# A change to a kernel

A Trainium2 kernel in raw Bass. Each change is traced through the code before it is run; then its result is given, and at the end why.

## The inputs

From the reference program:

~~~python
kernel_name = 'mk_lm_tower_d2_tok_ids256_r4_b534eb'
~~~

The reference program's inputs, by name, type and shape:

~~~text
x: int32 [16, 256]
itok_BS_0_63: int32 [16, 256]
L0_tok_move_table: float32 [250, 128]
L0_tok_pp_table: float32 [256, 32]
L0_tok_W: float32 [64, 160]
L0_tok_b: float32 [64]
L0_attn_Wk1: float32 [64, 64]
L0_attn_bk1: float32 [64]
L0_attn_Wk2: float32 [64, 64]
L0_attn_bk2: float32 [64]
L0_attn_Wq1: float32 [64, 64]
L0_attn_bq1: float32 [64]
L0_attn_Wq2: float32 [64, 64]
L0_attn_bq2: float32 [64]
L0_attn_Wv: float32 [64, 64]
L0_attn_bv: float32 [64]
L0_attn_ln_w: float32 [64]
L0_attn_ln_b: float32 [64]
L0_attn_Wo: float32 [64, 64]
L0_attn_bo: float32 [64]
L0_ffn_Wr: float32 [64, 8]
L0_ffn_br: float32 [8]
L0_ffn_ln_g: float32 [8, 64]
L0_ffn_ln_b: float32 [8, 64]
L0_ffn_W1: float32 [8, 64, 256]
L0_ffn_b1: float32 [8, 256]
L0_ffn_W2: float32 [8, 256, 64]
L0_ffn_b2: float32 [8, 64]
L1_attn_Wq: float32 [4, 64, 64]
L1_attn_Wk: float32 [4, 64, 64]
L1_attn_Wv: float32 [4, 64, 64]
L1_attn_Wo: float32 [4, 64, 64]
L1_attn_bo: float32 [4, 64]
L1_attn_ln1_g: float32 [4, 64]
L1_attn_ln1_b: float32 [4, 64]
L1_attn_W1: float32 [4, 64, 256]
L1_attn_b1: float32 [4, 256]
L1_attn_W2: float32 [4, 256, 64]
L1_attn_b2: float32 [4, 64]
L1_attn_ln2_g: float32 [4, 64]
L1_attn_ln2_b: float32 [4, 64]
L1_ffn_Wg: float32 [8, 64]
L1_ffn_bg: float32 [8]
L1_ffn_W1: float32 [8, 256, 64]
L1_ffn_b1: float32 [8, 256]
L1_ffn_W2: float32 [8, 64, 256]
L1_ffn_b2: float32 [8, 64]
~~~

## The kernel

This version passes the check below. Parts that the changes do not touch are left out, as marked.

~~~python
from contextlib import ExitStack
import concourse.bass as bass
from concourse import mybir
ALU = mybir.AluOpType
ACT = mybir.ActivationFunctionType
F32 = mybir.dt.float32
BF16 = mybir.dt.bfloat16
I32 = mybir.dt.int32
AX_X = mybir.AxisListType.X
P = 128
D = 64
S = 256
B = 16
G = 4
U = 2
GC = 512
# ... lines 17 to 19 left out
HID = 256
LAYERS = 4
DH = 8
EPS = 1e-5
PHASES = 64
MAGIC = 0x5F1FFFF9
NEWTON_A, NEWTON_B = 0.703952253, 2.38924456
# ... lines 27 to 33 stand in the diff
        self.count = [0] * 8
        self.at = {}
    def add(self, key, bank):
        self.at[key] = (bank, self.count[bank])
        self.count[bank] += 1
def plan_psum():
# ... lines 40 to 65 left out
    for g in range(G):
        plan.add(("v0", g), g % 2)
        for h in range(2):
            for jb in range(2):
                plan.add(("score", g, h, jb), 2 + 2 * h + jb)
        if 1 <= g < 3:
            plan.add(("ret", g - 1), 6 + (g - 1) % 2)
    for what, g, b in (("ret", 2, 6), ("xt", 0, 0), ("xt", 1, 7), ("o0", 0, 0), ("o0", 1, 7), ("ret", 3, 1),
                       ("xt", 2, 6), ("xt", 3, 7), ("o0", 2, 0), ("o0", 3, 1)):
        plan.add(("xt", 1, g) if what == "xt" else (what, g), b)
    def prepare(m, u, banks):
# ... lines 77 to 80 left out
        for n, key in enumerate(keys):
            plan.add(key, banks[n % len(banks)])
    def moe(m):
        prepare(m, 0, (5, 6, 7))
        plan.at["before experts", m] = list(plan.count)
# ... lines 86 to 89 left out
    plan.at["before L1"] = list(plan.count)
    moe(1)
    return plan.at
PAIRS = E // 2
STEPS = G * E
class Step:
    def __init__(self, m, u, pair, n):
        self.m, self.n, self.s, self.g = m, n, n // 2, 2 * u + n % 2
        self.ring = n % 2
        self.e = 2 * pair + self.s
        self.t = 2 * PAIRS * 4 * m + PAIRS * 4 * u + 4 * pair + n
        self.first = self.t < 2
        self.very_first = self.t == 0
# ... lines 103 to 111 stand in the diff
    def __init__(self, n):
        self.n, self.done = n, n + 1
        self.g, self.layer = n % G, n // G
        self.ring = n % 2
        self.last = self.layer == LAYERS - 1
def job_at(t, stage):
    return Job(t - stage) if 0 <= t - stage < JOBS else None
def bank_before(t, what, nth=1):
    at = [n for n, (w, _, _, k) in enumerate(BEAT) if w == what and k == nth][0]
    for back in range(1, 4 * len(BEAT)):
        ago, n = divmod(at - back, len(BEAT))
        name, stage, bank, k = BEAT[n]
        m = t + ago - stage
        if bank == BEAT[at][2] and 0 <= m < JOBS:
            return name, PER_JOB[name] * m + k
    return None, 0
class Chain:
    def __init__(self, eng, sem):
        self.eng, self.sem, self.n = eng, sem, 0
    def __call__(self, ins):
        ins.then_inc(self.sem, 1)
        self.n += 1
        return ins
    def settle(self):
        self.eng.wait_ge(self.sem, self.n)
def lm_tower(nc, a, out):
    use = plan_psum()
    ctx = ExitStack()
    with ctx:
        def sb(name, shape, dt=F32):
            return ctx.enter_context(nc.sbuf_tensor(name, shape, dt))
# ... lines 143 to 149 stand in the diff
        Cen = sb("Cen", [P, G * GC])
        Rest = sb("Rest", [P, G * GC])
        XT = sb("XT", [P, G * GC])
        mom = sb("mom", [P, G * E, 3])
        stat = sb("stat", [P, 4, G * E])
        Ph = sb("Ph", [P, G, 4 * GC])
# ... lines 156 to 158 left out
        Gk = sb("Gk", [P, 2, 2, GC])
        ff = Gk[:, :, :, :].rearrange("p a b c -> p (a b c)")[:, 0:LAYERS * (HID + P)].rearrange(
            "p (l c) -> p l c", l=LAYERS)
        Turn = Rest
        Sc = sb("Sc", [P, 2, 4, 384])
        Vt = sb("Vt", [P, G, GC])
        Hd = sb("Hd", [P, 2, 2, 2, GC])
        XE = Ph[:, 3, :]
        Acc = Rest
        w1all = Hd[0:D, :, :, :, :].rearrange("p a b c d -> p (a b c d)")[:, 0:E * HID]
        Tmp = sb("Tmp", [P, GC])
        Wb = sb("Wb", [P, 2, GC])
        Yt = Wb
        Qe = Ph[:, 0, :].rearrange("p (n c) -> p n c", n=G)
# ... lines 173 to 180 stand in the diff
        rt = sb("rt", [P, 8, UT])
        comb = sb("comb", [P, 16, 16])
        combr = sb("combr", [P, 16, 16])
        comb3 = sb("comb3", [P, 16, 3, 16], BF16)
        CT = sb("CT", [P, G * GC], BF16)
        ident = sb("ident", [P, P])
        identb = sb("identb", [P, P], BF16)
# ... lines 188 to 193 stand in the diff
        epos_i = sb("epos_i", [P, UT], I32)
        epos = sb("epos", [P, UT])
        prio_i = sb("prio_i", [P, UT * E], I32)
        prio = sb("prio", [P, UT * E])
        turn = sb("turn", [P, 8])
# ... lines 199 to 201 left out
        ppT = sb("ppT", [32, S])
# ... lines 203 to 214 left out
        rows0 = rows[:, 0:2 * D].rearrange("p (n d) -> p n d", n=2)
        bdg = sb("bdg", [P, 2, 2 * E])
        rowg = rows[:, 2 * D:2 * D + 2 * E].rearrange("p (n e) -> p n e", n=2)
        b2col = sb("b2col", [P, 2, E])
        b1all = sb("b1all", [P, 2, E, 2])
# ... lines 220 to 229 stand in the diff
        psum_full = [sem(f"psum_full{b}") for b in range(8)]
# ... lines 231 to 237 stand in the diff
        l1_means = [sem(f"l1_means{w}") for w in range(2)]
        centred = [sem(f"centred{w}") for w in range(2)]
        normed = [sem(f"normed{w}") for w in range(2)]
        w1m_in = [sem(f"w1m_in{m}") for m in range(2)]
        w2m_in = [sem(f"w2m_in{m}") for m in range(2)]
        out_done = sem("out_done")
        zeros_ready, consts_ready, ident_ready = sem("zeros_ready"), sem("consts_ready"), sem("ident_ready")
        pool_step, dve_step, act_step = sem("pool_step"), sem("dve_step"), sem("act_step")
        iota_ready, b1all_in, select_ready = sem("iota_ready"), sem("b1all_in"), sem("select_ready")
        tables_ready, onehot_ready = sem("tables_ready"), sem("onehot_ready")
        tab_lhs_ready = sem("tab_lhs_ready")
        means_ready, cen_ready, xn_ready = sem("means_ready"), sem("cen_ready"), sem("xn_ready")
        frac_ready, cs_ready, hx_ready = sem("frac_ready"), sem("cs_ready"), sem("hx_ready")
        gap_ready, tanh_ready = sem("gap_ready"), sem("tanh_ready")
        w1_scaled, comb_ready, b1_in = sem("w1_scaled"), sem("comb_ready"), sem("b1_in")
        up_made, up_read = sem("up_made"), sem("up_read")
# ... lines 254 to 259 stand in the diff
            eng.wait_ge(psum_full[b], n + 1)
        def taken(eng, key):
            b, n = use[key]
            eng.wait_ge(psum_free[b], n + 1)
        def bank_free(key):
# ... lines 265 to 267 left out
            return bank[b]
        def made(ins, key):
            ins.then_inc(psum_full[use[key][0]], 1)
        def read(ins, key):
            ins.then_inc(psum_free[use[key][0]], 1)
        def ps(key):
# ... lines 274 to 279 stand in the diff
        def l1_taken(eng, what, job):
            n = PER_JOB[what]
            eng.wait_ge(l1_read[what], n * job.n + n)
        def l1_reused(eng, what, job):
            if job.n >= 2:
                eng.wait_ge(l1_made[what], PER_JOB[what] * (job.n - 1))
# ... lines 286 to 290 left out
        def gslice(g):
            return slice(g * GC, (g + 1) * GC)
        def gsl(t, g):
            return t[:, gslice(g)]
        def usl(t, u):
            return t[:, u * UC:(u + 1) * UC].rearrange("p (t d) -> p t d", d=D)
        def tiles(t, g):
            return gsl(t, g).rearrange("p (t d) -> p t d", d=D)
        def row(ap, n=E):
            return ap.unsqueeze(1).broadcast_to([P, n, D])
        def wide(ap, n, d=D):
            return ap.unsqueeze(2).broadcast_to([P, n, d])
        @block.sync
        def _(sp):
            sp.dma_start(mtT[:, :], a["move_tableT"]).then_inc(tab_in, 16)
            sp.dma_start(tokW[:, :], a["tok_WT"][0:P, :]).then_inc(tab_in, 16)
            sp.dma_start(ppW[:, :], a["tok_WT"][P:P + 32, :]).then_inc(tab_in, 16)
            sp.dma_start(ppT[:, :], a["pp_tableT"]).then_inc(tab_in, 16)
            sp.dma_start(tokb[0:96, :], a["tok_b"].partition_broadcast(96)).then_inc(tab_in, 16)
            for g in range(G):
                sl = slice(g * UC, (g + 1) * UC)
                sp.dma_start(tok_i[:, sl], a["x"][sl].partition_broadcast(P)).then_inc(tok_in[g], 16)
                sp.dma_start(pp_i[0:96, sl], a["itok"][sl].partition_broadcast(96)).then_inc(tok_in[g], 16)
            def expert_weights(m):
                src = a[f"w1e{m}"].rearrange("e p c -> p e c")
                sp.dma_start(w1m[:, :, 0:HID + (m == 0)], src).then_inc(w1m_in[m], 16)
                sp.dma_start(w2m[:, :, :], a[f"w2e{m}"].rearrange("e p c -> p e c")).then_inc(w2m_in[m], 16)
# ... lines 318 to 329 stand in the diff
            for layer in range(LAYERS):
                sp.dma_start(ff[:, layer, HID:HID + P].rearrange("p (c d) -> p c d", c=2),
                             a["l1_W2"][layer].rearrange("(c p) d -> p c d", c=2)).then_inc(l1w_in, 16)
            sp.wait_ge(up_made, 4 * STEPS)
            sp.wait_ge(down_made, STEPS)
            expert_weights(1)
            for g in range(G):
                taken(sp, ("at", 1, g))
                for h in range(2):
                    for jb in range(2):
                        dst = out[4 * g + 2 * h + jb].rearrange("(j p) d -> p j d", p=P)
                        src = gsl(Hs, g).rearrange("p (b j k d) -> p b j k d", b=2, j=2, k=2)[:, jb, :, h, :]
                        sp.dma_start(dst, src).then_inc(out_done, 16)
            sp.wait_ge(out_done, 16 * B)
        @block.gpsimd
        def _(pool):
            step = Chain(pool, pool_step)
            gp = nc.gpsimd
            step(gp.iota(iota_i[:, :], [[0, 1]], base=0, channel_multiplier=1))
            step(gp.iota(epos_i[:, :], [[0, 4], [P, 2], [0, 2]], base=1, channel_multiplier=1))
            step(gp.iota(prio_i[:, :], [[0, UT], [-1, E]], base=E, channel_multiplier=0))
            step.settle()
            step(gp.tensor_copy(epos[:, :], epos_i[:, :]))
            step(gp.tensor_copy(prio[:, :], prio_i[:, :]))
            gp.tensor_copy(iota_f[:, 0:1], iota_i[:, :]).then_inc(iota_ready, 1)
            gp.memset(bd0[:, :, :], 0.0)
            gp.memset(bdg[:, :, :], 0.0)
            gp.memset(w_enc1[:, :, :], 0.0)
            gp.memset(w_enc2[:, :, :], 0.0)
            gp.memset(onescol[:, :], 1.0).then_inc(zeros_ready, 1)
            step(gp.memset(ident[:, :], 0.0))
            step(gp.memset(select[:, :, :], 0.0))
            step(gp.memset(headmask[:, :], 1.0))
            step(gp.memset(causal[:, :], 1.0))
            step.settle()
            gp.affine_select(out=ident[:, :], in_=ident[:, :], compare_op=ALU.not_equal, fill=1.0, base=0,
                             pattern=[[-1, P]], channel_multiplier=1).then_inc(ident_ready, 1)
            hm = headmask[:, :].rearrange("p (b c) -> p b c", c=DH)
            step(gp.affine_select(out=hm, in_=hm, compare_op=ALU.is_ge, fill=0.0, base=0,
                                  pattern=[[-DH, P // DH], [0, DH]], channel_multiplier=1))
            step.settle()
            step(gp.affine_select(out=hm, in_=hm, compare_op=ALU.is_ge, fill=0.0, base=DH - 1,
                                  pattern=[[DH, P // DH], [0, DH]], channel_multiplier=-1))
            for c in (0, 2):
# ... lines 374 to 381 stand in the diff
            gp.tensor_copy(identb[:, :], ident[:, :]).then_inc(consts_ready, 1)
            for part in range(3):
                sel = select[:, :, :].rearrange("p e (h d) -> p e h d", h=2)
                ins = gp.affine_select(out=sel, in_=sel, compare_op=ALU.not_equal, fill=1.0, base=-16 * part,
                                       pattern=[[-1, E], [-E, 2], [0, D]], channel_multiplier=1)
# ... lines 387 to 392 left out
            for u in range(U):
                pool.wait_ge(xn_ready, ln_count(0, u))
                step(gp.tensor_tensor(usl(Hs, u), usl(Hs, u), usl(Xs, u), ALU.add))
                step.settle()
                gp.tensor_tensor(usl(Hs, u), usl(Hs, u), row(rows0[:, 1, :], UT), ALU.add).then_inc(hx_ready, 1)
        @block.scalar
        def _(act):
            ac = nc.scalar
# ... lines 401 to 403 left out
            for h in range(2):
                hs = slice(h * D, (h + 1) * D)
                act.dma_start(w_enc1[hs, h, :], a["enc1"]).then_inc(enc_in, 16)
                act.dma_start(w_enc2[hs, h, :], a["enc2"][h]).then_inc(enc_in, 16)
                act.dma_start(bd0[hs, :, hs], a["Wvo"]).then_inc(enc_in, 16)
                act.dma_start(bdg[hs, :, h * E:(h + 1) * E], a["gates"]).then_inc(enc_in, 16)
# ... lines 410 to 413 left out
            act.dma_start(rows1[:, :, :, :].rearrange("p l w d -> p (l w d)"),
                          a["l1_rows"].partition_broadcast(P)).then_inc(l1_in, 16)
            for h in range(2):
                act.dma_start(b2c[h * D:(h + 1) * D, :],
                              a["l1_rows"].rearrange("(l w d) -> d l w", l=LAYERS, w=2)[:, :, 1]).then_inc(l1_in, 16)
            def xt_out(t, g):
                key = ("xt", t, g)
                full(act, key)
                if t == 0:
                    read(ac.copy(gsl(XT, g), ps(key)[:, :]), key)
                else:
                    read(ac.activation(gsl(XT, g), ps(key)[:, :], ACT.Identity, scale=v_ln0[:, 0:1],
                                       bias=v_ln0[:, 1:2]), key)
            def embed_out(g):
                full(act, ("embed", g))
                read(ac.copy(gsl(XT, g), ps(("embed", g))[:, :]), ("embed", g))
            embed_out(0)
            for g in range(G):
# ... lines 432 to 434 left out
                read(ac.copy(gsl(Hs, g), ps(("rows", g))[:, :]), ("rows", g))
                act.wait_ge(w1m_in[0], 16)
                for e in (2 * g, 2 * g + 1):
                    ac.activation(w1m[:, e, 0:HID], w1m[:, e, 0:HID], ACT.Copy,
                                  scale=w1m[:, e, HID:HID + 1]).then_inc(w1_scaled, 1)
            def gelus(u):
                for g in (2 * u, 2 * u + 1):
                    for h in range(2):
# ... lines 443 to 445 left out
                        read(ac.activation(Gk[:, g % 2, h, :], ps(("enc1", g, h))[:, :], ACT.Gelu,
                                           bias=v_b1[:, 0:1]), ("enc1", g, h))
            def tanhs(g):
                for kind in range(2):
                    for h in range(2):
# ... lines 451 to 453 left out
                        read(ac.activation(Ph[:, g, n * GC:(n + 1) * GC], ps(key)[:, :], ACT.Tanh,
# ... lines 455 to 460 left out
            xt_out(0, 2)
            xt_out(0, 3)
            tanhs(1)
            gelus(1)
# ... lines 465 to 475 stand in the diff
            for g in range(G):
                act.wait_ge(frac_ready, g + 1)
                ac.activation(Ph[:, g, :], Ph[:, g, :], ACT.Sin, scale=TWO_PI).then_inc(cs_ready, 1)
                if g >= 2:
# ... lines 480 to 486 left out
            def turned_out(m, g):
                key = ("xm", m, g)
                full(act, key)
                read(ac.copy(gsl(XT, g), ps(key)[:, :]), key)
            def tanh_gap(m, u):
                act.wait_ge(gap_ready, 2 * m + u + 1)
                ac.activation(rt[:, 6 + u, :], rt[:, 4 + u, :], ACT.Tanh, scale=0.5).then_inc(tanh_ready, 1)
            def operand_out(g):
                key = ("xe", 0, g)
                full(act, key)
                read(ac.copy(gsl(XE, g), ps(key)[:, :]), key)
            def weights_out(m, u):
                key = ("ct", m, u)
                full(act, key)
                read(ac.copy(CT[0:48, u * UC:(u + 1) * UC], ps(key)[0:48, :].bitcast(BF16)), key)
# ... lines 502 to 508 left out
            def experts(m):
                func = ACT.Gelu if m == 0 else ACT.Relu
                def hidden(st):
                    for k in range(4):
                        act.wait_ge(up_made, 4 * st.t + k + 1)
                        ac.activation(Hd[:, st.ring, k // 2, k % 2, :], bank[k][:, :], func,
# ... lines 515 to 518 left out
                    ac.copy(Wb[:, st.ring, :], bank[6][:, :]).then_inc(wb_read, 1)
# ... lines 520 to 536 left out
            scale = float(DH) ** -0.25
            def copy_out(what, job, dst):
                l1_full(act, what, job)
                ac.copy(dst, l1_bank(what)[:, :]).then_inc(l1_read[what], 1)
            def rows_out(what, job, n):
# ... lines 542 to 547 stand in the diff
                for jb in range(2):
                    c = slice(jb * S, (jb + 1) * S)
                    ins = ac.activation(Ke[:, g, c], l1_bank("k")[:, c], ACT.Exp, scale=scale,
# ... lines 551 to 557 stand in the diff
                for nth in range(1, 5):
                    l1_full(act, "fup", job, nth)
                    hc, h = (nth - 1) // 2, (nth - 1) % 2
                    ac.activation(Hd[:, job.ring, hc, h, :], l1_bank("fup", nth)[:, :], ACT.Gelu,
                                  bias=lvecs[:, job.layer, 4 + hc:5 + hc]).then_inc(l1_read["fup"], 1)
            def down_out(job):
                l1_reused(act, "yt", job)
                l1_full(act, "fdown", job)
                ac.activation(Yt[:, job.ring, :], l1_bank("fdown")[:, :], ACT.Identity,
                              bias=b2c[:, job.layer:job.layer + 1]).then_inc(l1_read["fdown"], 1)
            def beat(t):
                now, last, feed = job_at(t, 0), job_at(t, 1), job_at(t, 2)
                if now:
                    rows_out("xa", now, 0)
                if feed:
                    rows_out("xf", feed, 2)
                if last:
                    l1_reused(act, "o", last)
                    copy_out("qt", last, Qf[:, last.ring, :])
                if now:
                    keys_exp(now)
# ... lines 579 to 585 stand in the diff
                if feed:
                    down_out(feed)
            for t in range(BEATS):
                beat(t)
                if t == JOBS + 1:
# ... lines 591 to 596 left out
        def _(dve):
# ... lines 598 to 607 left out
            step(ve.tensor_tensor(turn[:, 4:5], turn[:, 3:4], iota_f[:, 0:1], ALU.subtract))
# ... lines 609 to 614 left out
            for part in range(3):
                step(ve.tensor_copy(ppR[:, part, 0:1], ppT[:, 0:1]))
                step(ve.tensor_tensor(ppR[:, part, 1:9], ppT[:, 31:249:31], ppT[:, 0:218:31], ALU.subtract))
                ins = ve.tensor_tensor(ppR[:, part, 9:10], ppT[:, 255:256], ppT[:, 248:249], ALU.subtract)
# ... lines 619 to 621 left out
            for n, rows in enumerate((P, 122)):
# ... lines 623 to 627 left out
                step(ve.tensor_tensor(tf[0:rows, 1, :], tf[0:rows, 0, :], tabs[0:rows, n, 0, :], ALU.subtract))
# ... lines 629 to 631 left out
                step(ve.tensor_tensor(tabs[0:rows, n, 2, :], tf[0:rows, 1, :], tabs[0:rows, n, 1, :], ALU.subtract))
# ... lines 633 to 642 left out
            step(ve.tensor_tensor(tf[0:96, 1, :], tf[0:96, 0, :], pptab[0:96, :], ALU.subtract))
# ... lines 644 to 647 left out
            ve.tensor_tensor(pptab[64:96, :], tf[64:96, 1, :], ppmid[64:96, :], ALU.subtract).then_inc(tables_ready, 1)
            def one_hot(g):
# ... lines 650 to 652 left out
                sl = slice(g * UC, (g + 1) * UC)
# ... lines 654 to 707 left out
            def layernorm(k, u, src, dst, eps=EPS):
# ... lines 709 to 711 left out
                ve.tensor_tensor(usl(Cen, u), usl(src, u), wide(mom[:, u * UT:(u + 1) * UT, 1], UT),
                                 ALU.subtract).then_inc(cen_ready, 1)
                r = inv_sqrt(u, eps)
                dve.wait_ge(cen_ready, mean_count(k, u))
                ve.tensor_tensor(usl(dst, u), usl(Cen, u), wide(r, UT), ALU.mult).then_inc(xn_ready, 1)
            def operand_norm(u):
                r = inv_sqrt_again(u)
                dve.wait_ge(xn_ready, ln_count(2, u))
                ve.tensor_tensor(usl(Xn, u), usl(Xs, u), wide(r, UT), ALU.mult).then_inc(xn_ready, 1)
# ... lines 721 to 748 left out
            for g in range(G):
# ... lines 750 to 755 left out
                ve.tensor_tensor(Ph[:, g, :], Ph[:, g, :], Turn[:, :], ALU.subtract).then_inc(frac_ready, 1)
# ... lines 757 to 812 left out
            def route_second(u):
# ... lines 814 to 817 left out
                ve.tensor_tensor(rt[:, 4 + u, :], rt[:, 0, :], rt[:, 1, :], ALU.subtract).then_inc(gap_ready, 1)
            def route_weights(m, u):
# ... lines 820 to 835 left out
                ve.tensor_tensor(comb3[:, cs, 2, :], combr[:, cs, :], comb3[:, cs, 1, :],
                                 ALU.subtract).then_inc(comb_ready, 1)
                dve.wait_ge(comb_ready, 2 * m + u + 1)
            def weigh(st):
# ... lines 840 to 846 left out
                if not st.opens:
                    ve.tensor_tensor(gsl(Acc, st.g), gsl(Acc, st.g), Tmp[:, :], ALU.add).then_inc(acc_done, 1)
                    dve.wait_ge(acc_done, st.added)
            def mixed(m, g):
                key = ("at", m, g)
                full(dve, key)
                read(ve.tensor_tensor(gsl(Hs, g), gsl(Hs, g), ps(key)[:, :], ALU.add), key)
# ... lines 854 to 860 left out
            layernorm(2, 0, Hs, Xs)
# ... lines 862 to 869 left out
            layernorm(2, 1, Hs, Xs)
# ... lines 871 to 889 left out
            layernorm(4, 0, Hs, Xs)
# ... lines 891 to 899 left out
            kstep, qstep, rstep = Chain(dve, keys_step), Chain(dve, queries_step), Chain(dve, root_step)
            def keys_max(job):
                g = job.g
                l1_full(dve, "k", job)
                kstep(ve.tensor_reduce(ksm[:, g, 0, :], l1_bank("k")[:, :].rearrange("p (b t) -> p b t", b=2),
                                       AX_X, ALU.max))
                kstep.settle()
                ve.tensor_scalar(ksm[:, g, 1, :], ksm[:, g, 0, :], -(float(DH) ** -0.25), None,
                                 ALU.mult).then_inc(negm_ready, 1)
            def keys_sum(job):
                g = job.g
                l1_taken(dve, "k", job)
                kstep(ve.reciprocal(ksm[:, g, 3, :], ksm[:, g, 2, :]))
# ... lines 913 to 926 stand in the diff
            def queries_inverse(job):
                qstep.settle()
                qstep(ve.reciprocal(small[:, job.g, 2, :], small[:, job.g, 1, :]))
            def queries_norm(job):
                qstep.settle()
                ve.tensor_tensor(heads(Qe, job.g), heads(Qe, job.g), wide(small[:, job.g, 2, :], D, DH),
# ... lines 933 to 951 stand in the diff
                    c = (job.g * E + t) * D
                    ve.bn_stats(l1mom[:, ring, w, t:t + 2, :].rearrange("p t s -> p (t s)"),
                                Xs[:, c:c + 2 * D].rearrange("p (t d) -> p d t", t=2)).then_inc(l1_means[w], 1)
            def centre(job, w, ring, nth):
                dve.wait_ge(l1_means[w], 4 * nth)
                ve.tensor_tensor(tiles(Cen, job.g), tiles(Xs, job.g), wide(l1mom[:, ring, w, :, 1], E),
                                 ALU.subtract).then_inc(centred[w], 1)
            def roots(attn, feed):
                lo = 0 if feed else E
                v, y, z, w = (l1stat[:, k, lo:2 * E] for k in range(4))
                dve.wait_ge(l1_means[1], 4 * attn.done)
                if feed:
                    dve.wait_ge(l1_means[0], 4 * feed.done)
                var = l1mom[:, attn.ring, :, :, :].rearrange("p w e s -> p (w e) s")[:, lo:2 * E, 2]
# ... lines 966 to 968 left out
            def scaled(job, w, nth):
                rstep.settle()
                dve.wait_ge(centred[w], nth)
                ve.tensor_tensor(tiles(Xn, job.g), tiles(Cen, job.g), wide(l1stat[:, 2, w * E:(w + 1) * E], E),
                                 ALU.mult).then_inc(normed[w], 1)
            def finished(g):
                l1_taken(dve, "yt", Job(JOBS - G + g))
                step(ve.tensor_tensor(gsl(Hs, g), gsl(Hs, g), gsl(Xs, g), ALU.add))
            def beat(t):
                now, attn, feed = job_at(t, 0), job_at(t, 1), job_at(t, 2)
                old = job_at(t, 3)
                if old and old.last:
# ... lines 981 to 1000 stand in the diff
                    scaled(old, 0, old.done)
                if attn:
                    scaled(attn, 1, attn.done)
                if t == JOBS:
                    step.settle()
                    layernorm(5, 0, Hs, Xn)
                if now:
# ... lines 1008 to 1021 stand in the diff
            for t in range(1, BEATS - 1):
                beat(t)
                if t == JOBS:
                    route_scores(1, 0)
# ... lines 1026 to 1051 left out
        def _(pe):
            te = nc.tensor
            def col(g, j):
                return slice(g * GC + j * P, g * GC + (j + 1) * P)
            def transpose4(key, src):
                dst = bank_free(key)
                for j in range(4):
                    ins = te.transpose(dst[:, j * P:(j + 1) * P], src[:, j * P:(j + 1) * P], ident[:, :])
                made(ins, key)
            def xt(t, g, src):
                pe.wait_ge(xn_ready, ln_count(t, g // 2))
                transpose4(("xt", t, g), gsl(src, g))
            pe.wait_ge(tab_in, 5 * 16)
            pe.wait_ge(tab_lhs_ready, 1)
            for n, (lhs, rhs, rows) in enumerate(((mtT[:, 0:P], tokW, P), (mtT[:, P:250], tokW, 122),
                                                  (ppR[:, :, :], ppW, 96))):
                dst = bank_free(("table", n))
                made(te.matmul(dst[0:rows, 0:D], lhs, rhs[:, :], start=True, stop=True), ("table", n))
            def bias_through_w1():
                pe.wait_ge(b1_in, 32)
                dst = bank_free(("b1", 0))
                for e in range(E):
                    for hc in range(2):
                        c = e * HID + hc * P
                        ins = te.matmul(dst[:, 2 * e + hc:2 * e + hc + 1], w1all[:, c:c + P], blnT[:, e:e + 1],
# ... lines 1077 to 1080 left out
            def embed(g):
# ... lines 1082 to 1086 left out
                for n, (table, hot) in enumerate(terms):
                    for h in range(2):
                        ins = te.matmul(dst[h * D:(h + 1) * D, :], table, hot[:, h * GC:(h + 1) * GC],
# ... lines 1090 to 1201 left out
            def operands_in(m, u):
                keys = [("xe" if m == 0 else "xm", m, g) for g in (2 * u, 2 * u + 1)] + [("ct", m, u)]
                last = {}
                for key in keys:
                    b, n = use[key]
                    last[b] = n + 1
                for b, c in last.items():
                    pe.wait_ge(psum_free[b], c)
            def experts(m):
                operand = XE if m == 0 else XT
                def up(st):
                    for k in range(4):
                        hs = slice(k % 2 * D, (k % 2 + 1) * D)
                        if not st.very_first:
                            pe.wait_ge(up_read, 4 * st.t + k - 3)
                        te.matmul(bank[k][:, :], w1m[hs, st.e, k // 2 * P:(k // 2 + 1) * P],
                                  operand[hs, gslice(st.g)], start=True, stop=True).then_inc(up_made, 1)
                    if not st.very_first:
                        pe.wait_ge(wb_read, st.t)
                    te.matmul(bank[6][:, :], select[:, st.e, :], CT[:, gslice(st.g)], start=True,
                              stop=True).then_inc(wb_made, 1)
                def down(st):
# ... lines 1224 to 1226 left out
                    for hc in range(2):
                        for h in range(2):
                            ins = te.matmul(bank[4 + st.ring][h * D:(h + 1) * D, :],
                                            w2m[:, st.e, hc * D:(hc + 1) * D],
                                            Hd[:, st.ring, hc, h, :], start=(hc == 0), stop=(hc == 1))
                    ins.then_inc(down_made, 1)
                def turn_back(g):
                    last = Step(m, g // 2, PAIRS - 1, 2 + g % 2)
                    pe.wait_ge(acc_done, last.added)
                    transpose4(("at", m, g), gsl(Acc, g))
# ... lines 1237 to 1269 left out
            prepare(0, 0)
            experts(0)
            for b in range(8):
                pe.wait_ge(psum_free[b], use["before L1"][b])
            def l1_free(t, what, nth=1):
# ... lines 1275 to 1322 stand in the diff
                    dst = l1_free(t, "fup", nth)
                    hc, h = (nth - 1) // 2, (nth - 1) % 2
                    hs = slice(h * D, (h + 1) * D)
                    te.matmul(dst[:, :], ff[hs, job.layer, hc * P:(hc + 1) * P], XT[hs, gslice(job.g)], start=True,
                              stop=True).then_inc(l1_made["fup"], 1)
            def feed_down(t, job):
                dst = l1_free(t, "fdown")
                l1_taken(pe, "fup", job)
                for hc in range(2):
                    for h in range(2):
                        ins = te.matmul(dst[h * D:(h + 1) * D, :], ff[:, job.layer, HID + hc * D:HID + (hc + 1) * D],
                                        Hd[:, job.ring, hc, h, :], start=(hc == 0), stop=(hc == 1))
                ins.then_inc(l1_made["fdown"], 1)
            def beat(t):
                now, last, feed, old = (job_at(t, stage) for stage in range(4))
                if now:
                    pe.wait_ge(normed[0], now.done)
                    turn(t, "xa", gsl(Xn, now.g))
                if feed:
                    pe.wait_ge(normed[1], feed.done)
                    turn(t, "xf", gsl(Xn, feed.g))
# ... lines 1344 to 1364 stand in the diff
                    feed_down(t, feed)
                if now:
                    context(t, now)
            pe.wait_ge(l1w_in, L1_WEIGHTS * 16)
            for t in range(BEATS):
                beat(t)
                if t == JOBS + 1:
                    pe.wait_ge(l1_read["xa"], JOBS)
                    pe.wait_ge(l1_read["kt"], JOBS)
                    pe.wait_ge(l1_read["m"], JOBS)
                    pe.wait_ge(l1_read["fup"], 4 * JOBS)
# ... lines 1376 to 1378 left out
            for what, n in PER_JOB.items():
                pe.wait_ge(l1_read[what], n * JOBS)
            turn_weights(1, 0)
            experts(1)
def kernel(**inputs):
# ... lines 1384 to 1388 left out
        return np.concatenate(xs, axis=axis)
    def twice(w1, *more):
        return cat(cat(w1, w1, axis=1), *(cat(v, v)[:, :, None] for v in more))
# ... lines 1392 to 1396 left out
    arrays = {
# ... lines 1398 to 1413 left out
        "l1_attn": cat(n[l1 + "Wq"], n[l1 + "Wk"], n[l1 + "Wv"], n[l1 + "Wo"]),
        "l1_W1": n[l1 + "W1"], "l1_W2": n[l1 + "W2"],
        "l1_vecs": cat(
            cat(*[np.stack([n[l1 + v] for v in ("ln1_g", "ln1_b", "ln2_g", "ln2_b")], -1)] * 2, axis=1),
            n[l1 + "b1"].reshape(LAYERS, 2, P).transpose(0, 2, 1)).transpose(1, 0, 2),
# ... lines 1419 to 1426 left out
    out = nc.dram_tensor("out_0", (B, S, D), F32, kind="ExternalOutput").ap()
# ... lines 1428 to 1430 left out
~~~

## The check

Each version is built for the chip and then run in the instruction-level simulator with its race detector on. The run must end, and the outputs must be finite and agree with the reference within bounds. A version can fail by a data race, a semaphore race, a deadlock, NaN or inf, wrong values, a read of memory that it has not written, or a refusal by the build. The simulator fills memory that was never written with NaN and refuses most reads of bytes that still belong to an earlier tile. The race detector takes semaphore waits and drains, with what follows from them, as order. Queue order serves between TensorE's matmuls and transposes, except in the row-tile case below; on another engine it does not order a compute instruction's write after an earlier compute instruction's read, whatever the distance. It also counts as data races, when nothing orders them, two engines on one PSUM bank and 32-partition quadrant, reads included; two matmuls from different row tiles of one tiling mode into one bank and quadrant; and two Pool instructions in which different Q7 cores both read or both write the same 16 partitions, the cores being counted from each operand's start partition. A wait on an engine's compute instruction covers its earlier compute instructions. Most reads of SBUF or PSUM bytes last written under another tensor's name are refused, padding included.

## Change 1, to the kernel above

~~~diff
--- before.py
+++ after.py
@@ -27,7 +27,7 @@
 ROUND = float(3 * 2 ** 22)
 VEC_DMAS = 3
 L1_DMAS = 4
-L1_WEIGHTS = 14
+L1_WEIGHTS = 8
 TWO_PI = 6.283185
 class PsumPlan:
     def __init__(self):
@@ -103,9 +103,10 @@
         self.opens = self.e == 0
         self.added = (PAIRS * 4 - 2) * (2 * m + u) + max(4 * pair + n - 1, 0)
 JOBS = LAYERS * G
-BEAT = (("xa", 0, 5, 1), ("xf", 2, 0, 1), ("yt", 3, 2, 1), ("m", 1, 7, 1), ("k", 0, 4, 1), ("qt", 1, 0, 1),
-        ("q", 0, 3, 1), ("o", 1, 0, 1), ("fup", 2, 1, 1), ("fup", 2, 7, 2), ("fup", 2, 6, 3), ("fup", 2, 2, 4),
-        ("v", 0, 1, 1), ("kt", 0, 7, 1), ("fdown", 2, 3, 1), ("ctx", 0, 1, 1))
+BEAT = (("xa", 0, 5, 1), ("xf", 2, 0, 1), ("yt", 3, 1, 1), ("k", 0, 5, 1), ("m", 1, 6, 1), ("qt", 1, 4, 1),
+        ("qv", 0, 0, 1), ("qv", 0, 1, 2), ("o", 1, 2, 1), ("o", 1, 3, 2),
+        ("fup", 2, 7, 1), ("fup", 2, 4, 2), ("fup", 2, 6, 3), ("fup", 2, 3, 4),
+        ("kt", 0, 6, 1), ("fdown", 2, 4, 1), ("ctx", 0, 7, 1))
 PER_JOB = {what: max(n for w, _, _, n in BEAT if w == what) for what, *_ in BEAT}
 BEATS = JOBS + 3
 class Job:
@@ -143,7 +144,8 @@
         def sem(name):
             return ctx.enter_context(nc.semaphore(name))
         ctx.enter_context(nc.allow_non_contiguous_dma("small vectors and weights, once"))
-        bank = [ctx.enter_context(nc.psum_tensor(f"bank{b}", [P, GC], F32)) for b in range(8)]
+        banks = ctx.enter_context(nc.psum_tensor("banks", [P, 8, GC], F32))
+        bank = [banks[:, b, :] for b in range(8)]
         Hs = sb("Hs", [P, G * GC])
         Xs = sb("Xs", [P, G * GC])
         Xn = sb("Xn", [P, G * GC])
@@ -173,8 +175,8 @@
         Ke = Ph[:, 1, :].rearrange("p (n c) -> p n c", n=G)
         Kt = Ph[:, 2, 0:UC].rearrange("p (n c) -> p n c", n=2)
         Qf = Ph[:, 2, UC:2 * UC].rearrange("p (n c) -> p n c", n=2)
-        Cm = sb("Cm", [P, 2, 2, P])
-        Mm = sb("Mm", [P, 2, 2, P])
+        Cm = sb("Cm", [P, 2, 2, D])
+        Mm = sb("Mm", [P, 2, 2, D])
         small = sb("small", [P, G, 3, D])
         ksm = sb("ksm", [P, G, 4, 2])
         route = sb("route", [P, 8, UT * E])
@@ -188,6 +190,7 @@
         select = sb("select", [P, E, P], BF16)
         onescol = sb("onescol", [P, 1])
         headmask = sb("headmask", [P, P])
+        mask = sb("mask", [P, D])
         causal = sb("causal", [P, 384])
         iota_i = sb("iota_i", [P, 1], I32)
         iota_f = sb("iota_f", [P, 4])
@@ -220,10 +223,10 @@
         blnT = sb("blnT", [D, E])
         w1m = sb("w1m", [P, E, HID + 4])
         w2m = sb("w2m", [P, E, P])
-        bd1 = sb("bd1", [P, LAYERS, 4, P])
+        w4 = sb("w4", [P, LAYERS, 4 * D])
         lvecs = sb("lvecs", [P, LAYERS, 6])
         b2c = sb("b2c", [P, LAYERS])
-        boB = sb("boB", [P, LAYERS, P])
+        boB = sb("boB", [P, LAYERS, D])
         l1mom = sb("l1mom", [P, 2, 2, E, 3])
         l1stat = sb("l1stat", [P, 4, 2 * E])
         rows1 = sb("rows1", [P, LAYERS, 2, D])
@@ -231,7 +234,7 @@
         psum_free = [sem(f"psum_free{b}") for b in range(8)]
         tok_in = [sem(f"tok_in{g}") for g in range(G)]
         tab_in, enc_in, vec_in, l1_in = sem("tab_in"), sem("enc_in"), sem("vec_in"), sem("l1_in")
-        l1w_in, l1_zeros, bo_ready = sem("l1w_in"), sem("l1_zeros"), sem("bo_ready")
+        l1w_in, bo_ready = sem("l1w_in"), sem("bo_ready")
         keys_step, queries_step, root_step = sem("keys_step"), sem("queries_step"), sem("root_step")
         l1_made = {what: sem(f"{what}_made") for what in PER_JOB}
         l1_read = {what: sem(f"{what}_read") for what in PER_JOB}
@@ -254,6 +257,7 @@
         wb_made, wb_read = sem("wb_made"), sem("wb_read")
         down_made, down_read, acc_done = sem("down_made"), sem("down_read"), sem("acc_done")
         negm_ready, qe_ready, qn_ready = sem("negm_ready"), sem("qe_ready"), sem("qn_ready")
+        shifted = sem("shifted")
         block = ctx.enter_context(nc.Block())
         def full(eng, key):
             b, n = use[key]
@@ -274,6 +278,9 @@
             return bank[use[key][0]]
         def l1_bank(what, nth=1):
             return bank[[b for w, _, b, k in BEAT if w == what and k == nth][0]]
+        def qv_part(w):
+            b = [b for what, _, b, k in BEAT if what == "qv" and k == 1][0]
+            return banks[:, b:b + 2, :].rearrange("p h (j w d) -> p j h w d", j=4, w=2)[:, :, :, w, :]
         def l1_full(eng, what, job, nth=None):
             n = PER_JOB[what]
             eng.wait_ge(l1_made[what], n * job.n + (nth or n))
@@ -318,12 +325,9 @@
             sp.dma_start(w1all, a["w1all"]).then_inc(b1_in, 16)
             sp.dma_start(blnT[:, :], a["blnT"]).then_inc(b1_in, 16)
             expert_weights(0)
-            sp.wait_ge(l1_zeros, 1)
-            for layer in range(LAYERS):
-                for h in range(2):
-                    hs = slice(h * D, (h + 1) * D)
-                    sp.dma_start(bd1[hs, layer, :, hs],
-                                 a["l1_attn"][layer].rearrange("d (w n) -> d w n", w=4)).then_inc(l1w_in, 16)
+            for h in range(2):
+                sp.dma_start(w4[h * D:(h + 1) * D, :, :],
+                             a["l1_attn"].rearrange("l d c -> d l c")).then_inc(l1w_in, 16)
             full(sp, ("enc2", 3, 1, 1))
             for h in range(2):
                 sp.dma_start(ff[h * D:(h + 1) * D, :, 0:HID], a["l1_W1"].rearrange("l d n -> d l n")).then_inc(l1w_in, 16)
@@ -374,8 +378,6 @@
                 tri = causal[:, c * P:(c + 1) * P]
                 step(gp.affine_select(out=tri, in_=tri, compare_op=ALU.is_ge, fill=0.0, base=0,
                                       pattern=[[1, P]], channel_multiplier=-1))
-            gp.memset(boB[:, :, :], 0.0)
-            gp.memset(bd1[:, :, :, :], 0.0).then_inc(l1_zeros, 1)
             gp.memset(comb3[:, :, :, :], 0.0)
             gp.memset(CT[:, :], 0.0)
             pool.wait_ge(ident_ready, 1)
@@ -465,11 +467,7 @@
             tanhs(2)
             tanhs(3)
             act.wait_ge(l1_in, L1_DMAS * 16)
-            act.wait_ge(l1_zeros, 1)
-            for h in range(2):
-                hs = slice(h * D, (h + 1) * D)
-                ac.activation(boB[hs, :, hs], rows1[hs, :, 0, :], ACT.Copy,
-                              scale=1.0 / (D // DH)).then_inc(bo_ready, 1)
+            ac.activation(boB[:, :, :], rows1[:, :, 0, :], ACT.Copy, scale=1.0 / (D // DH)).then_inc(bo_ready, 1)
             def retrieved(g):
                 full(act, ("ret", g))
                 read(ac.copy(gsl(Xn, g), ps(("ret", g))[:, :]), ("ret", g))
@@ -542,6 +540,9 @@
                 l1_full(act, what, job)
                 ac.activation(gsl(XT, job.g), l1_bank(what)[:, :], ACT.Identity, scale=lvecs[:, job.layer, n:n + 1],
                               bias=lvecs[:, job.layer, n + 1:n + 2]).then_inc(l1_read[what], 1)
+            def values_out(job):
+                l1_full(act, "qv", job)
+                ac.copy(Vt[:, job.g, :].rearrange("p (j h d) -> p j h d", j=4, h=2), qv_part(1)).then_inc(l1_read["qv"], 2)
             def keys_exp(job):
                 g = job.g
                 act.wait_ge(negm_ready, job.done)
@@ -551,7 +552,7 @@
                                         bias=ksm[:, g, 1, jb:jb + 1], accum_out=ksm[:, g, 2, jb:jb + 1])
                 ins.then_inc(l1_read["k"], 1)
             def queries_exp(job):
-                l1_taken(act, "q", job)
+                act.wait_ge(shifted, job.done)
                 ac.activation(Qe[:, job.g, :], Qe[:, job.g, :], ACT.Exp, scale=scale).then_inc(qe_ready, 1)
             def hidden_out(job):
                 l1_reused(act, "fdown", job)
@@ -579,7 +580,7 @@
                 if feed:
                     hidden_out(feed)
                 if now:
-                    copy_out("v", now, Vt[:, now.g, :])
+                    values_out(now)
                     l1_reused(act, "ctx", now)
                     copy_out("kt", now, Kt[:, now.ring, :])
                     queries_exp(now)
@@ -913,14 +914,16 @@
             def heads(t, g):
                 return t[:, g, :].rearrange("p (n d) -> p n d", d=DH)
             def queries_max(job):
-                l1_full(dve, "q", job)
-                q = l1_bank("q")[:, :].rearrange("p (n d) -> p n d", d=DH)
-                qstep(ve.tensor_reduce(small[:, job.g, 0, :], q, AX_X, ALU.max))
+                l1_full(dve, "qv", job)
+                q = qv_part(0).rearrange("p j h (n d) -> p j h n d", d=DH)
+                qstep(ve.tensor_reduce(small[:, job.g, 0, :].rearrange("p (j h n) -> p j h n", j=4, h=2), q, AX_X, ALU.max))
             def queries_shift(job):
                 qstep.settle()
-                q = l1_bank("q")[:, :].rearrange("p (n d) -> p n d", d=DH)
-                ve.tensor_tensor(heads(Qe, job.g), q, wide(small[:, job.g, 0, :], D, DH),
-                                 ALU.subtract).then_inc(l1_read["q"], 1)
+                q = qv_part(0).rearrange("p j h (n d) -> p j h n d", d=DH)
+                top = small[:, job.g, 0, :].rearrange("p (j h n) -> p j h n", j=4, h=2)
+                ve.tensor_tensor(Qe[:, job.g, :].rearrange("p (j h n d) -> p j h n d", j=4, h=2, d=DH), q,
+                                 top.unsqueeze(4).broadcast_to([P, 4, 2, DH, DH]),
+                                 ALU.subtract).then_inc(shifted, 1)
             def queries_sum(job):
                 dve.wait_ge(qe_ready, job.done)
                 qstep(ve.tensor_reduce(small[:, job.g, 1, :], heads(Qe, job.g), AX_X, ALU.add))
@@ -933,19 +936,25 @@
                                  ALU.mult).then_inc(qn_ready, 1)
             def context_out(job):
                 l1_full(dve, "ctx", job)
-                ve.tensor_tensor(Cm[:, job.ring, :, :], l1_bank("ctx")[:, 0:S].rearrange("p (b n) -> p b n", b=2),
-                                 headmask[:, :].unsqueeze(1).broadcast_to([P, 2, P]),
+                ve.tensor_tensor(Cm[:, job.ring, :, :], l1_bank("ctx")[:, 0:P].rearrange("p (b n) -> p b n", b=2),
+                                 mask[:, :].unsqueeze(1).broadcast_to([P, 2, D]),
                                  ALU.mult).then_inc(l1_read["ctx"], 1)
             def mix_out(job):
                 kstep.settle()
                 l1_full(dve, "m", job)
                 for jb in range(2):
-                    ins = ve.scalar_tensor_tensor(Mm[:, job.ring, jb, :], l1_bank("m")[:, jb * P:(jb + 1) * P],
+                    ins = ve.scalar_tensor_tensor(Mm[:, job.ring, jb, :], l1_bank("m")[:, jb * D:(jb + 1) * D],
                                                   ksm[:, job.g, 3, jb:jb + 1], boB[:, job.layer, :], ALU.mult, ALU.add)
                 ins.then_inc(l1_read["m"], 1)
-            def add_out(what, job):
-                l1_full(dve, what, job)
-                ve.tensor_tensor(gsl(Xs, job.g), gsl(Xs, job.g), l1_bank(what)[:, :], ALU.add).then_inc(l1_read[what], 1)
+            def feed_in(job):
+                l1_full(dve, "yt", job)
+                ve.tensor_tensor(gsl(Xs, job.g), gsl(Xs, job.g), l1_bank("yt")[:, :], ALU.add).then_inc(l1_read["yt"], 1)
+            def attn_in(job):
+                b = [b for what, _, b, k in BEAT if what == "o" and k == 1][0]
+                l1_full(dve, "o", job)
+                x = gsl(Xs, job.g).rearrange("p (j h e) -> p h j e", j=4, h=2)
+                ve.tensor_tensor(x, x, banks[:, b:b + 2, 0:S].rearrange("p h (j e) -> p h j e", j=4),
+                                 ALU.add).then_inc(l1_read["o"], 2)
             def measure(what, job, w, ring):
                 l1_taken(dve, what, job)
                 for t in range(0, E, 2):
@@ -981,20 +990,21 @@
                     old = None
                 if now:
                     keys_max(now)
+                if attn:
+                    mix_out(attn)
                 if old:
                     measure("yt", old, 0, old.ring)
                 if now:
                     queries_max(now)
+                if attn:
+                    attn_in(attn)
                 if old:
                     centre(old, 0, old.ring, old.done)
+                if attn:
+                    measure("o", attn, 1, attn.ring)
                 if now:
                     queries_shift(now)
                 if attn:
-                    add_out("o", attn)
-                if now:
-                    keys_sum(now)
-                if attn:
-                    measure("o", attn, 1, attn.ring)
                     roots(attn, old)
                     centre(attn, 1, attn.ring, attn.done)
                 if old:
@@ -1008,14 +1018,15 @@
                     queries_sum(now)
                     context_out(now)
                     queries_inverse(now)
+                    keys_sum(now)
                     queries_norm(now)
                 if feed:
-                    add_out("yt", feed)
+                    feed_in(feed)
                     if feed.last:
                         finished(feed.g)
-                if now:
-                    mix_out(now)
-            dve.wait_ge(bo_ready, 2)
+            step(ve.tensor_tensor(mask[:, :], headmask[:, 0:D], headmask[:, D:P], ALU.add))
+            step.settle()
+            dve.wait_ge(bo_ready, 1)
             beat(0)
             layernorm(4, 1, Hs, Xs)
             first_norms(1)
@@ -1275,48 +1286,65 @@
                 name, count = bank_before(t, what, nth)
                 if name is not None:
                     pe.wait_ge(l1_read[name], count)
+                if name == "qv":
+                    pe.wait_ge(shifted, (count + 1) // 2)
                 return l1_bank(what, nth)
             def turn(t, what, src):
                 dst = l1_free(t, what)
                 for j in range(4):
                     ins = te.transpose(dst[:, j * P:(j + 1) * P], src[:, j * P:(j + 1) * P], ident[:, :])
                 ins.then_inc(l1_made[what], 1)
-            def project(t, what, job, w):
-                dst = l1_free(t, what)
+            def queries_values(t, job):
+                for h in range(2):
+                    l1_free(t, "qv", h + 1)
+                w = w4[:, job.layer, :].rearrange("p (w n) -> p w n", w=4)
                 for j in range(4):
-                    ins = te.matmul(dst[:, j * P:(j + 1) * P], XT[:, col(job.g, j)], bd1[:, job.layer, w, :],
-                                    start=True, stop=True)
-                ins.then_inc(l1_made[what], 1)
+                    for h in range(2):
+                        hs = slice(h * D, (h + 1) * D)
+                        ins = te.matmul(l1_bank("qv", h + 1)[:, j * P:(j + 1) * P], XT[hs, col(job.g, j)],
+                                        w[hs, 0:3:2, :], start=True, stop=True)
+                ins.then_inc(l1_made["qv"], 2)
             def keys(t, job):
                 l1_taken(pe, "xa", job)
                 dst = l1_free(t, "k")
-                te.matmul(dst[:, :], bd1[:, job.layer, 1, :], gsl(XT, job.g), start=True,
-                          stop=True).then_inc(l1_made["k"], 1)
+                for h in range(2):
+                    hs = slice(h * D, (h + 1) * D)
+                    ins = te.matmul(dst[hs, :], w4[hs, job.layer, D:2 * D], XT[hs, gslice(job.g)], start=True, stop=True)
+                ins.then_inc(l1_made["k"], 1)
             def context(t, job):
                 l1_taken(pe, "kt", job)
-                l1_taken(pe, "v", job)
+                l1_taken(pe, "qv", job)
                 dst = l1_free(t, "ctx")
                 for jb in range(2):
                     for jj in range(2):
-                        c = slice((2 * jb + jj) * P, (2 * jb + jj + 1) * P)
-                        ins = te.matmul(dst[:, jb * P:(jb + 1) * P], Vt[:, job.g, c], Kt[:, job.ring, c],
-                                        start=(jj == 0), stop=(jj == 1))
+                        j = 2 * jb + jj
+                        for h in range(2):
+                            ins = te.matmul(dst[h * D:(h + 1) * D, jb * D:(jb + 1) * D],
+                                            Vt[:, job.g, (2 * j + h) * D:(2 * j + h + 1) * D],
+                                            Kt[:, job.ring, (2 * j + h) * D:(2 * j + h + 1) * D],
+                                            start=(jj == 0), stop=(jj == 1))
                 ins.then_inc(l1_made["ctx"], 1)
             def mix(t, job):
                 l1_taken(pe, "ctx", job)
                 dst = l1_free(t, "m")
                 for jb in range(2):
-                    ins = te.matmul(dst[:, jb * P:(jb + 1) * P], Cm[:, job.ring, jb, :], bd1[:, job.layer, 3, :],
-                                    start=True, stop=True)
+                    for h in range(2):
+                        hs = slice(h * D, (h + 1) * D)
+                        ins = te.matmul(dst[hs, jb * D:(jb + 1) * D], Cm[hs, job.ring, jb, :],
+                                        w4[hs, job.layer, 3 * D:4 * D], start=True, stop=True)
                 ins.then_inc(l1_made["m"], 1)
             def attend(t, job):
                 l1_taken(pe, "m", job)
                 l1_taken(pe, "qt", job)
-                dst = l1_free(t, "o")
+                for h in range(2):
+                    l1_free(t, "o", h + 1)
                 for j in range(4):
-                    ins = te.matmul(dst[:, j * P:(j + 1) * P], Qf[:, job.ring, j * P:(j + 1) * P],
-                                    Mm[:, job.ring, j // 2, :], start=True, stop=True)
-                ins.then_inc(l1_made["o"], 1)
+                    for h in range(2):
+                        hs = slice(h * D, (h + 1) * D)
+                        ins = te.matmul(l1_bank("o", h + 1)[:, j * D:(j + 1) * D],
+                                        Qf[hs, job.ring, j * P:(j + 1) * P], Mm[hs, job.ring, j // 2, :],
+                                        start=True, stop=True)
+                ins.then_inc(l1_made["o"], 2)
             def feed_up(t, job):
                 l1_taken(pe, "xf", job)
                 for nth in range(1, 5):
@@ -1344,21 +1372,19 @@
                 if old:
                     l1_taken(pe, "fdown", old)
                     turn(t, "yt", Yt[:, old.ring, :])
-                if last:
-                    mix(t, last)
                 if now:
                     keys(t, now)
                 if last:
+                    mix(t, last)
                     pe.wait_ge(qn_ready, last.done)
                     turn(t, "qt", Qe[:, last.g, :])
                 if now:
-                    project(t, "q", now, 0)
+                    queries_values(t, now)
                 if last:
                     attend(t, last)
                 if feed:
                     feed_up(t, feed)
                 if now:
-                    project(t, "v", now, 2)
                     l1_taken(pe, "k", now)
                     turn(t, "kt", Ke[:, now.g, :])
                 if feed:
~~~

### Trace

1. Hunks in order.
- `L1_WEIGHTS` goes 14 → 8.
- `BEAT` moves banks. `q` and `v` become `qv` (banks 0, 1), and `o` takes banks 2, 3.
- One PSUM tensor `banks` [P, 8, GC] replaces eight; `bank[b]` is a view of it.
- `Cm`, `Mm` and `boB` narrow to D columns. `mask` [P, D] is new, and `w4` replaces `bd1`.
- `l1_zeros` goes and `shifted` is added. `qv_part(w)` views both qv banks.
- SP issues two `w4` DMAs. Pool loses two memsets. ScalarE writes `boB` in one instruction.
- ScalarE: `values_out` reads qv, and `queries_exp` waits on `shifted`.
- VectorE: new views in `queries_max` and `queries_shift`; `context_out`, `mix_out`, `attn_in` and the beat order change; `mask` is built.
- TensorE: `l1_free` adds a `shifted` wait; the projections run as 64-row tiles.

2. Weight count. `w4` gives 2 increments of 16, the `ff` W1 loop 2, and the `ff` W2 loop 4. The sum is 8, equal to `L1_WEIGHTS`. `w4` is a fresh buffer that the two halves fill completely, so the lost `l1_zeros` wait protects nothing. `boB[:, :, :]` is written entirely from `rows1` after the `l1_in` wait, and one `bo_ready` increment meets `dve.wait_ge(bo_ready, 1)`. `mask` is written from `headmask` and settled before `beat(0)`. It adds the two halves, and on partition p only one half holds the 1.0 block, so its column pattern is the head block of p modulo 64, as intended. VectorE's ordering after Pool's `headmask` rests on left-out lines.

3. Do the row tiles meet in a bank and quadrant?
- `queries_values`: h=0 uses rows 0–63 into bank 0, h=1 rows 64–127 into bank 1.
- `attend`: banks 2 and 3 by h.
- `keys` and `mix`: h chooses output partitions 0–63 or 64–127, so different quadrants.
- `context` contracts all 128 rows. For jb=0 it issues start for h=0 and h=1, which lie in different quadrants, then adds. jb=1 starts only after jb=0 is complete, so clearing the bank's bits harms no open group.
All of these close.

4. Do the new counts fit? `PER_JOB["qv"]` = 2. `queries_values` increments made by 2 and `values_out` increments read by 2. For job m the bank wait has count 2m+1 or 2m+2, and `(count + 1) // 2` is m+1 either way, which `shifted` reaches after `queries_shift(m)`. For `o`, made and read each advance by 2. The Trainium skill's overview says compute semaphores increment by 1; whether the builder refuses 2 is not shown.

5. Could the new order deadlock? A middle beat, t=5, has now=5, last=4, feed=3, old=2.
- TensorE's `yt` (bank 1) waits for qv job 4, read and shifted in beat 4.
- `k` (bank 5) waits for `xa` 5. `m` (bank 6) waits for `kt` 4.
- `qv` waits for `xf` (bank 0, ScalarE) and `yt` (bank 1, VectorE's `feed_in` at the end of its beat 4).
- `attend` waits for `mix_out(4)`, which VectorE runs right after `keys_max(5)`.
- `fup` 4 (bank 3) waits for `attn_in(4)`, issued before `queries_shift(5)`.
- `kt` needs `keys_exp(5)`; `queries_exp(5)` needs `queries_shift(5)`.
No cycle appears. At t=JOBS+1 the left wait list lacks `k`, now the later user of bank 5, but TensorE already passed `l1_taken(pe, "k", now)` before `kt`.

6. Are the operands legal? `queries_shift` gives `tensor_tensor` a five-dim view [P, 4, 2, 8, 8]. The skill's VectorE operand page describes `s3s3d3_tt` as three 3-D patterns. In the q view n and d merge into 64 contiguous elements, leaving three free dims. The broadcast view has j, h, n merging, leaving two. The output is contiguous. The patterns can therefore be expressed in three; whether the builder merges them is not shown. Each VectorE instruction here has one PSUM input.

7. Who reads banks 0 and 1 now? Formerly `q` lay in bank 3 and was read by VectorE alone, while `v` lay in bank 1 and was read by ScalarE. Now `qv_part(0)` and `qv_part(1)` are interleaved column ranges of the same two banks, on all 128 partitions. ScalarE executes `l1_full(act, "qv", job)` and then `ac.copy(..., qv_part(1))`. VectorE executes `l1_full(dve, "qv", job)`, then `tensor_reduce` over `qv_part(0)`, then `tensor_tensor` over it. Is anything ordering the two engines?

8. First trip, t=0: last, feed and old are absent. ScalarE runs `rows_out("xa")`, `keys_exp(0)`, `values_out(0)`, copies `kt`, then `queries_exp(0)`. VectorE runs `keys_max(0)`, `queries_max(0)`, `queries_shift(0)`. `keys_exp` waits on `negm_ready`, so it follows `keys_max`, but that instruction precedes `queries_max`. The `shifted` wait sits in `queries_exp`, after `values_out`. VectorE has no wait on `l1_read["qv"]` before its two reads. Both sides are released by the same `l1_made["qv"]` value of 2, so `values_out(0)` is unordered with both VectorE reads.

9. Middle trip, t=5: `hidden_out(3)` comes before `values_out(5)` and needs `fup` 4, which needed `attn_in(4)`, which follows `queries_max(5)` on VectorE. That orders `values_out` after the max. `queries_shift(5)` comes later, after `measure("o", attn, ...)`, and nothing ScalarE has waited on covers it. The conflict therefore persists. At the last job, t=15, the chain is the same.

10. Does a read against a read count? The PSUM page of the Trainium skill says two engines on one bank and quadrant collide, ScalarE read with VectorE read included, even at disjoint columns. The check says the same. The other shared bank, `k`, is ordered: `keys_max` → `negm_ready` → `keys_exp`. So qv is the fault.

11. Forecast: the version should fail with a PSUM bank conflict on banks 0 and 1 between ScalarE's `values_out` and VectorE's `queries_max` or `queries_shift`, already unordered in beat 0. A build refusal over the five-dim `tensor_tensor` or the increment by 2 would come earlier, but it is only possible and no printed line establishes it. Deadlock, stale weights and accumulation bits closed.

Verdict before the run: it fails with a data race (chance of passing: 5 in 100).

### Result

The version failed with a data race.

~~~text
PsumBankConflict: PSUM bank conflict (core 0): Activation READ(banks) and the earlier DVE READ(banks) both use PSUM bank 0, partitions 0-31, and nothing orders them: the earlier instruction is DVE instruction #387 and engine Activation is only synchronized with DVE instructions through #386.
Prior Instruction I-2285 : DVE TensorReduce wait:S[qv_made]>=2 out=[dt.float32@small_set:[[768, 128], [1, 64]]] in=[dt.float32@banks_set:[[4096, 128], [128, 4], [512, 2], [8, 8], [1, 8]]] op=AluOpType.max axis=AxisListType.X  update:S[queries_step]++1
Current Instruction I-668 : ACT TensorCopy out=[dt.float32@Vt_set:[[2048, 128], [1, 512]]] in=[dt.float32@banks_set+64:[[4096, 128], [128, 4], [512, 2], [1, 64]]]  update:S[qv_read]+=2
~~~

## Trying a fix

Step 8 found this fault: the Activation read is `values_out`'s copy, and DVE instruction #387, a TensorReduce, is `queries_max`; Activation is synchronized only through #386. A repair needs ScalarE to wait for `shifted` before the copy, covering both VectorE reads, step 9's included.

~~~diff
--- before.py
+++ after.py
@@ -543,4 +543,5 @@
             def values_out(job):
                 l1_full(act, "qv", job)
+                act.wait_ge(shifted, job.done)
                 ac.copy(Vt[:, job.g, :].rearrange("p (j h d) -> p j h d", j=4, h=2), qv_part(1)).then_inc(l1_read["qv"], 2)
             def keys_exp(job):
~~~

`shifted` reaches `job.done` after `queries_max` and `queries_shift`, so both precede the copy in every beat. VectorE reaches the shift needing `mix_out` and `attn_in`, whose TensorE inputs need only earlier ScalarE work, so no cycle appears. `queries_exp` already takes the same count. The remaining risk is a second fault that the first one hid, in the new bank plan, the row tiles or the left-out hand-over to the last experts. Chance of passing: 82 in 100.

The patched version passed the check.

The run confirms that the added wait orders `values_out` after both VectorE reads and closes no cycle in the simulator; the patched version was not run on a chip. The patch cures the fault. It gives up the copy running before `queries_shift`: the copy now also follows `measure`, which stands ahead of the shift in VectorE's queue. In beats with a feed job, the copy already followed `attn_in`, as step 9 shows.

## Why change 1 failed

The rule is that two engines on one PSUM bank and quadrant must be ordered, reads included; the check states it, and so does the Trainium skill's PSUM page. That page measured ScalarE-read with VectorE-read raising `PSUM_COLLISION` and returning wrong data, even at disjoint columns, so an overlap harms a chip. Before the change, `q` and `v` had separate banks, each with one reader.

The trace in hindsight. Steps 7, 8 and 10 decided it and hold. The message shows only the pair of copy and reduce, so step 9's point, that in beats with a feed job the shift alone stays unordered, was not run.

The result settles step 6's doubt over the five-dim `tensor_tensor` and step 4's over increments of 2: the program was built, and the message prints `+=2`. The patched version's pass supports steps 3 and 5 in the simulator. In step 2, the ordering of VectorE after `headmask` rested on left-out lines.

To carry over. When a change packs results read by two engines into the same PSUM bank and quadrant, check that a wait, direct or through other engines, orders one engine's read after the other's last read; a shared wait on the matmul's completion does not order the readers.
